# A change to a kernel

A Trainium2 kernel in raw Bass. Each change is traced through the code before it is run; then its result is given, and at the end why.

## The inputs

From the reference program:

~~~python
kernel_name = 'mk_seq_preln_d1_jaxref_r8_09df77'
_drawn_inputs = setup_inputs
def setup_inputs(seed: int=0):
    np.random.seed(seed)
    _w = jnp.asarray
    def _L0_attn_setup():
        import jax, jax.numpy as jnp
        import numpy as np
        HIDDEN = 512
        HEADS = 32
        D_K = HIDDEN // HEADS
        key = jax.random.key(seed)
        ks = jax.random.split(key, 5)
        scale = 1.0 / np.sqrt(HIDDEN)
        x = jax.random.normal(ks[0], (2, 256, HIDDEN), dtype=jnp.float32)
        w_q = jax.random.uniform(ks[1], (HIDDEN, HIDDEN), jnp.float32, -scale, scale)
        w_k = jax.random.uniform(ks[2], (HIDDEN, HIDDEN), jnp.float32, -scale, scale)
        w_v = jax.random.uniform(ks[3], (HIDDEN, HIDDEN), jnp.float32, -scale, scale)
        w_o = jax.random.uniform(ks[4], (HIDDEN, HIDDEN), jnp.float32, -scale, scale)
        return {'x': x, 'w_q': w_q, 'w_k': w_k, 'w_v': w_v, 'w_o': w_o}
    _L0_attn_in = _L0_attn_setup()
    def _L0_ffn_setup():
        import jax, jax.numpy as jnp
        import numpy as np
        import math
        SQRT7 = math.sqrt(7.0)
        EPS = 1e-05
        def int4_quant(x):
            beta = jnp.mean(jnp.abs(x), axis=-1, keepdims=True)
            x_q = jnp.clip(jnp.round(x * SQRT7 / (beta + EPS)), -8, 7)
            return x_q * (beta * SQRT7) / SQRT7
        def int8_quant(x):
            gamma = jnp.max(jnp.abs(x), axis=-1, keepdims=True)
            x_q = jnp.clip(jnp.round(x * 127.0 / (gamma + EPS)), -128, 127)
            return x_q * gamma / 127.0
        def bitlinear(x, w, scale):
            w_mean = jnp.mean(jnp.abs(w))
            w_q = jnp.clip(jnp.round(w / (w_mean + EPS)), -1.0, 1.0)
            w_eff = w_q * w_mean * scale
            return jnp.einsum('...i,oi->...o', x, w_eff)
        key = jax.random.key(seed)
        ks = jax.random.split(key, 4)
        H, I = (512, 1376)
        B, S = (2, 256)
        x = jax.random.normal(ks[0], (B, S, H), dtype=jnp.float32)
        w_gate = jax.random.uniform(ks[1], (I, H), jnp.float32, -1.0, 1.0) / np.sqrt(H)
        w_up = jax.random.uniform(ks[2], (I, H), jnp.float32, -1.0, 1.0) / np.sqrt(H)
        w_down = jax.random.uniform(ks[3], (H, I), jnp.float32, -1.0, 1.0) / np.sqrt(I)
        ones = jnp.ones((1,), jnp.float32)
        return {'x': x, 'w_gate': w_gate, 'w_up': w_up, 'w_down': w_down, 's_gate': ones, 's_up': ones, 's_down': ones}
    _L0_ffn_in = _L0_ffn_setup()
    _d = {'L0_attn_x': _L0_attn_in['x'], 'L0_attn_w_q': _L0_attn_in['w_q'], 'L0_attn_w_k': _L0_attn_in['w_k'], 'L0_attn_w_v': _L0_attn_in['w_v'], 'L0_attn_w_o': _L0_attn_in['w_o'], 'L0_ffn_w_gate': _L0_ffn_in['w_gate'], 'L0_ffn_w_up': _L0_ffn_in['w_up'], 'L0_ffn_w_down': _L0_ffn_in['w_down'], 'L0_ffn_s_gate': _L0_ffn_in['s_gate'], 'L0_ffn_s_up': _L0_ffn_in['s_up'], 'L0_ffn_s_down': _L0_ffn_in['s_down']}
    _x0 = _d['L0_attn_x']
    _d['L0_attn_x'] = jax.random.normal(jax.random.fold_in(jax.random.key(seed), 1), (2, 1024, 512), dtype=_x0.dtype)
    del _x0
    return _d
def setup_inputs(seed=0):
    import zlib
    import numpy as np
    out = dict(_drawn_inputs(seed))
    spreads = {}
    factors = {}
    for name, (base, spread) in spreads.items():
        noise = np.random.default_rng([zlib.crc32(name.encode()), seed]).standard_normal(out[name].shape)
        drawn = base * np.exp(spread * noise) if base else spread * noise
        out[name] = jnp.asarray(drawn.astype(out[name].dtype))
    for name, factor in factors.items():
        out[name] = (out[name] * factor).astype(out[name].dtype)
    return out
~~~

## The kernel

This version passes the check below. Parts that the changes do not touch are left out, as marked.

~~~python
from contextlib import ExitStack
import numpy as np
import concourse.bass as bass
from concourse import mybir
ALU = mybir.AluOpType
ACT = mybir.ActivationFunctionType
AX = mybir.AxisListType
F32 = mybir.dt.float32
BF16 = mybir.dt.bfloat16
FP16 = mybir.dt.float16
I32 = mybir.dt.int32
P = 128
BATCH, SEQ, HID = 2, 1024, 512
HEADS, DK = 32, 16
INTER = 1376
LN_EPS = 1e-5
Q_EPS = 1e-5
SQRT7 = float(np.sqrt(7.0))
MAGIC = 12582912.0
TOK = BATCH * SEQ
TILES = TOK // P
BT = SEQ // P
KT = HID // P
SH = P // DK
SUPERS = BATCH * HEADS // SH
SPB = HEADS // SH
GH = 4
HALF = 512
KEYT = SEQ // P
STEPS = 4 * KEYT
EARLY_TRANSPOSES = {8: 8, 10: 12}
AHEAD = 16
SIDE = 64
PAIRS = SH // 2
ROWS = 3 * DK
AUG = ROWS + 2
AUX_HIGH, AUX_LOW = 32768.0, 8.0
HALF_RANGE = 32768.0
EXPONENT = 0x7F800000
IT = (INTER + P - 1) // P
ILAST = INTER - (IT - 1) * P
MEAN_BANK = (3, 3, 7)
JOBS = 4 * SUPERS
UNITS = 4 * SUPERS
# ... lines 45 to 51 stand in the diff
CHAIN = (1, 0, 2)
NORM_BANK = (7, 6, 3)
CH = INTER // 4
WCOL = KT * INTER
DCOL = IT * HID
def build(nc, x, wqT, wkT, wvT, woT, wgT, wuT, wdT, s_gate, s_up, s_down, out):
    ctx = ExitStack()
    with ctx:
        def sb(name, shape, dt):
            return ctx.enter_context(nc.sbuf_tensor(name, shape, dt))
        def sem(name):
            return ctx.enter_context(nc.semaphore(name))
        parts_d = nc.dram_tensor("parts_d", [SUPERS, 2, SH, 2, DK, SEQ], FP16, kind="Internal").ap()
        att_d = nc.dram_tensor("att_d", [BATCH, 2 * DK, SH, SPB, SEQ], F32, kind="Internal").ap()
        rden_d = nc.dram_tensor("rden_d", [BATCH, SH, SPB, SEQ], F32, kind="Internal").ap()
        XV = sb("XV", [P, 4, 4096], F32)
        QK = sb("QK", [P, 2, PAIRS, 2, SEQ], FP16)
        PB = sb("PB", [P, 3, GH, HALF], F32)
        spl = sb("spl", [P, 2, 3, HALF], FP16)
        qk32 = sb("qk32", [P, 2, HALF], F32)
        Vg = sb("Vg", [P, 2, KEYT, GH, 32], F32)
        wqk = sb("wqk", [P, 2, 2, KT, HID], FP16)
        wo = sb("wo", [P, KT, HID], F32)
        OS = sb("OS", [P, 2, HALF], F32)
        tg = sb("tg", [P, KT, INTER], BF16)
        tu = sb("tu", [P, KT, INTER], BF16)
        td = sb("td", [P, IT, HID], BF16)
        ident = sb("ident", [P, P], F32)
        identb = sb("identb", [P, P], BF16)
        identh = sb("identh", [P, P], FP16)
# ... lines 82 to 90 left out
        nmb = sb("nmb", [P, 4, 2, 2, 2], FP16)
        nmT = sb("nmT", [2 * GH, 2, HALF], FP16)
# ... lines 93 to 112 left out
        def xin(t):
            return XV[:, 3, t % 4 * HID:(t % 4 + 1) * HID] if 4 <= t < 8 else PB[:, 0, t % 4]
        xnr = PB[:, 1]
# ... lines 116 to 121 left out
        DQ = DCOL // 4
# ... lines 123 to 131 left out
        num = [XV[:, 1, :].rearrange("p (g t) -> p g t", g=SPB), XV[:, 2, :].rearrange("p (g t) -> p g t", g=SPB)]
        rdn = QK[:, :, :, :, :].rearrange("p s q h t -> p (s q h t)").bitcast(F32).rearrange(
            "p (b g t) -> p b g t", b=BATCH, g=SPB)
        den = qk32[:, :, 0:256]
        xh = XV[:, 0, 0:1024].rearrange("p (s n) -> p s n", s=2)
        att = XV[:, 0, 1024:2048].rearrange("p (s g t) -> p s g t", s=2, g=SPB)
        junk = XV[:, 0, 2048:2560]
        hin = XV[:, 3, 0:2 * INTER].rearrange("p (s n) -> p s n", s=2)
        rel = XV[:, 3, 2 * INTER:2 * INTER + 2 * CH].rearrange("p (s n) -> p s n", s=2)
        xr = PB[:, 0]
        outt = PB[:, 1, 0:2]
        vgb = Vg[:, :, :, :, :].rearrange("p s k h d -> p (s k h d)").bitcast(BF16)
        xq = vgb[:, 0:1024].rearrange("p (s n) -> p s n", s=2)
        xqT = vgb[:, 1024:2048].rearrange("p (s k t) -> p s k t", s=2, k=KT)
        qi = spl[:, :, :, :].rearrange("p s a n -> p (s a n)").bitcast(BF16)[:, 0:2 * INTER].rearrange("p (s n) -> p s n", s=2)
        qiT = PB[:, 2].rearrange("p h n -> p (h n)").bitcast(BF16)[:, 0:2 * IT * P].rearrange(
            "p (s k t) -> p s k t", s=2, k=IT)
        wraw = [t[:, :, :].rearrange("p k n -> p (k n)").bitcast(F32)[:, 0:KT * HID].rearrange("p (k n) -> p k n", k=KT)
                for t in (td, tu)] + [wo[:, :, :]]
        wv = PB[:, 2].rearrange("p h n -> p (h n)").bitcast(FP16).rearrange("p (a k n) -> p a k n", a=2, k=KT)
        wpart = [wqk[:, 0], wqk[:, 1], wv]
        xparts = [XV[:, b, :].bitcast(FP16).rearrange("p (a k t) -> p a k t", a=2, k=KT) for b in range(BATCH)]
        crow = OS[0:1, :, :].bitcast(FP16).rearrange("p r n -> p (r n)").rearrange("p (r n) -> p r n", r=2)
        ps = ctx.enter_context(nc.psum_tensor("ps", [P, 8, 512], F32))
        x_in = [sem(f"x_in{r}") for r in range(8)]
        s_in, wo_in = sem("s_in"), sem("wo_in")
        raw_in = [sem(f"raw_in{w}") for w in range(3)]
        consts, ident_ok, id_zero = sem("consts"), sem("ident_ok"), sem("id_zero")
        bn_step, stats, var_ok, rs_ready = sem("bn_step"), sem("stats"), sem("var_ok"), sem("rs_ready")
        xn_ready, xt_psum, xt_copy = sem("xn_ready"), sem("xt_psum"), sem("xt_copy")
        v_psum, v_copy = sem("v_psum"), sem("v_copy")
        w_abs, w_tot, w_psum, w_fac, w_step = sem("w_abs"), sem("w_tot"), sem("w_psum"), sem("w_fac"), sem("w_step")
        w_round, w_min, w_tern = ([sem(f"{name}{w}") for w in range(3)] for name in ("w_round", "w_min", "w_tern"))
        s_psum3 = sem("s_psum3")
        job_psum, job_copy, job_split, spl_step = sem("job_psum"), sem("job_copy"), sem("job_split"), sem("spl_step")
        parts_out = [sem(f"parts_out{r}") for r in range(2)]
        k_stack, q_stack = sem("k_stack"), [sem(f"q_stack{h}") for h in range(2)]
        aux_set, aux_in = sem("aux_set"), sem("aux_in")
        wn_in, wn_sum, wn_psum, wn_tot = [sem(f"wn_in{w}") for w in range(3)], sem("wn_sum"), sem("wn_psum"), sem("wn_tot")
        wn_pow, wn_step, wn_scale, es_ready = sem("wn_pow"), sem("wn_step"), sem("wn_scale"), sem("es_ready")
        w_high, w_low, xl_ready, v_back = sem("w_high"), sem("w_low"), sem("xl_ready"), sem("v_back")
        vg_ready, vg_ones = sem("vg_ready"), sem("vg_ones")
        s_psum, s_used = sem("s_psum"), sem("s_used")
        nm_ready, nm_step, nm_parts = sem("nm_ready"), sem("nm_step"), sem("nm_parts")
        rows_psum, rows_used = sem("rows_psum"), sem("rows_used")
        nm_in = [sem(f"nm_in{r}") for r in range(2)]
        st_psum, probs, av_done = sem("st_psum"), sem("probs"), sem("av_done")
        os_copy, os_out = sem("os_copy"), [sem(f"os_out{r}") for r in range(2)]
        den_in = [sem(f"den_in{b}") for b in range(2)]
        num_in = [sem(f"num_in{b}") for b in range(2)]
        rdn_in = [sem(f"rdn_in{b}") for b in range(2)]
        den_rec, rden_out = sem("den_rec"), sem("rden_out")
        xr_in = [sem(f"xr_in{r}") for r in range(4)]
        att_ready, o_psum, x2_ready, f_stats = sem("att_ready"), sem("o_psum"), sem("x2_ready"), sem("f_stats")
        f_bn, f_var, f_rs, xh_ready, x_abs = sem("f_bn"), sem("f_var"), sem("f_rs"), sem("xh_ready"), sem("x_abs")
        q_step, xq_ready, xq_psum, xq_copy = sem("q_step"), sem("xq_ready"), sem("xq_psum"), sem("xq_copy")
        g_psum, u_psum, rel_ready, sq_ready = sem("g_psum"), sem("u_psum"), sem("rel_ready"), sem("sq_ready")
        h_ready, hm_step, hs_ready, y_ready, qi_ready = (sem("h_ready"), sem("hm_step"), sem("hs_ready"),
                                                         sem("y_ready"), sem("qi_ready"))
        qt_psum, qt_copy, d_psum, o_ready = sem("qt_psum"), sem("qt_copy"), sem("d_psum"), sem("o_ready")
        out_done = [sem(f"out_done{r}") for r in range(4)]
        scal_ok, down_zero, waits_carried = sem("scal_ok"), sem("down_zero"), sem("waits_carried")
        block = ctx.enter_context(nc.Block())
        def own_wait(eng, semaphore, value):
            eng.wait_ge(semaphore, value)
            eng.sem_inc(waits_carried, 1)
        def first(n, limit):
            return isinstance(n, int) and n < limit
        def step_items(step):
            found = []
            for j in range(4):
                n = (step + AHEAD) * 4 + j
                found.append((n // SUP_ITEMS, n % SUP_ITEMS // UNIT_ITEMS, n % UNIT_ITEMS))
            return found
        def item_at(sup, unit, k):
# ... lines 207 to 214 stand in the diff
            return AV_BANK + (n + 1) % 2
        def job_in(unit):
            n = unit + JOBS_AHEAD
            return n if 0 <= unit and n < JOBS else None
        def tile_bank(t):
            return t % 4 if t < BT else 6 + t % 2
        def pe_tile_transpose(pe, t):
            pe.wait_ge(xn_ready, t + 1)
            back = 4 if t < BT else 2
            if t == BT:
                pe.wait_ge(job_copy, JOBS_AHEAD)
            elif t >= back:
                pe.wait_ge(xt_copy, t - back + 1)
                pe.wait_ge(xl_ready, t - back + 1)
            for k in range(KT):
                last = nc.tensor.transpose(ps[:, tile_bank(t), k * P:(k + 1) * P], xnr[:, t % 4, k * P:(k + 1) * P], ident[:])
            last.then_inc(xt_psum, 1)
        PRODUCTS = ((0, 0), (0, 1), (1, 0))
        def pe_tile_values(pe, t, k):
            if k == 0:
                if t == 0:
                    pe.wait_ge(w_low, 3)
                    pe.wait_ge(scal_ok, 1)
                if t in (0, 4, 8, 12):
                    pe.wait_ge(xt_copy, t + 4)
                    pe.wait_ge(xl_ready, t + 4)
                if t >= 2:
                    pe.wait_ge(v_copy, t - 1)
            for m, (a, b) in enumerate(PRODUCTS):
                last = nc.tensor.matmul(ps[:, 4 + t % 2, :], xparts[t // BT][:, a, k, t % BT * P:(t % BT + 1) * P],
                                        wv[:, b, k, :], start=(k == 0 and m == 0), stop=(k == KT - 1 and m == 2))
            if k == KT - 1:
                last.then_inc(v_psum, 1)
        def pe_mean(pe, w):
            pe.wait_ge(w_tot, w + 1)
            if w == 0:
                pe.wait_ge(wn_tot, 3)
            elif w == 1:
                pe.wait_ge(w_fac, 1)
            nc.tensor.matmul(ps[:, MEAN_BANK[w], 8 * w:8 * w + 1], ones[:], wtot[:, w:w + 1], start=True, stop=True)\
                .then_inc(w_psum, 1)
        def pe_norm(pe, w):
            pe.wait_ge(wn_sum, CHAIN.index(w) + 1)
            nc.tensor.matmul(ps[:, NORM_BANK[w], w:w + 1], ones[:], sqsum[:, w:w + 1], start=True, stop=True)\
                .then_inc(wn_psum, 1)
        def pe_job(pe, n, m):
            sup, qk, half = job_of(n)
# ... lines 262 to 268 stand in the diff
                    pe.wait_ge(xt_copy, 4 + 4 * half)
                    pe.wait_ge(xl_ready, 4 + 4 * half)
                    if n >= 2:
                        pe.wait_ge(job_copy, n - 1)
            group = sup % SPB
            last = nc.tensor.matmul(ps[:, job_bank(n), :], wqk[:, qk, a, k, group * P:(group + 1) * P],
# ... lines 275 to 280 stand in the diff
            set_, half = unit // 2, unit % 2
            at = item_at(sup, unit, k)
            if k == 0:
                if unit == 0:
                    pe.wait_ge(k_stack, sup * 64 + 64)
                if unit < 2:
                    pe.wait_ge(q_stack[half], sup * 64 + 64)
            if at < S_BANKS:
                pe.wait_ge(xt_copy, BT)
                pe.wait_ge(xl_ready, BT)
            else:
                pe.wait_ge(s_used, at - S_BANKS + 1)
            rows = slice(side * SIDE, side * SIDE + ROWS)
            nc.tensor.matmul(ps[:, at % S_BANKS, :],
                             QK[rows, sup % 2, 2 * set_ + p, 0, half * HALF + qt * P:half * HALF + (qt + 1) * P],
                             QK[rows, sup % 2, 2 * set_ + p, 1, kh * HALF:(kh + 1) * HALF],
                             start=True, stop=True).then_inc(s_psum, 1)
        def pe_max_rows(pe, unit):
            pe.wait_ge(nm_parts, unit + 1)
# ... lines 300 to 310 stand in the diff
            last.then_inc(rows_psum, 1)
# ... lines 312 to 318 stand in the diff
                if sup == 0 and unit == 0:
# ... lines 320 to 329 stand in the diff
        def pe_av(pe, sup, step):
            unit, kt = step // KEYT, step % KEYT
            set_, at = unit // 2, sup * 4 + unit
            pe.wait_ge(probs, sup * 4 * STEPS + (4 * step + 4))
# ... lines 334 to 347 stand in the diff
            def item(step, j):
                ahead, unit, k = step_items(step)[j]
                if not (last and ahead):
# ... lines 351 to 376 stand in the diff
            pe.wait_ge(att_ready, t + 1)
            if not first(t, 1):
                pe.wait_ge(x2_ready, t)
            for g in range(SPB):
                last = nc.tensor.matmul(ps[:, 0, :], att[:, r % 2, g, :], wo[:, g, :],
                                        start=(g == 0), stop=(g == SPB - 1))
            last.then_inc(o_psum, 1)
        def pe_xq_transpose(pe, t, r):
            pe.wait_ge(xq_ready, t + 1)
            if not first(t, 2):
                pe.wait_ge(qt_copy, (t - 1) * 2)
            dst = ps[:, 1, :].bitcast(BF16)
            for k in range(KT):
                last = nc.tensor.transpose(dst[:, k * P:(k + 1) * P], xq[:, r % 2, k * P:(k + 1) * P], identb[:])
            last.then_inc(xq_psum, 1)
        def pe_gate_up(pe, t, r):
            pe.wait_ge(xq_copy, t + 1)
            for c in range(4):
                n = t * 4 + c
                for w, bank, ready, used in ((tg, 2, g_psum, rel_ready), (tu, 4, u_psum, h_ready)):
                    if not first(n, 2):
                        pe.wait_ge(used, n - 1)
                    for k in range(KT):
                        last = nc.tensor.matmul(ps[:, bank + c % 2, 0:CH], xqT[:, r % 2, k, :],
                                                w[:, k, c * CH:(c + 1) * CH], start=(k == 0), stop=(k == KT - 1))
                    last.then_inc(ready, 1)
        def pe_inner_transpose(pe, t, r):
            pe.wait_ge(qi_ready, t + 1)
            if not first(t, 1):
                pe.wait_ge(qt_copy, t * 2)
            for k in range(IT):
                n = P if k < IT - 1 else ILAST
                dst = ps[:, 6, :].bitcast(BF16)[0:n, k * P:(k + 1) * P] if k < 8 else \
                    ps[:, 1, :].bitcast(BF16)[0:n, (k - 4) * P:(k - 3) * P]
                last = nc.tensor.transpose(dst, qi[:, r % 2, k * P:k * P + n], identb[:])
                if k in (7, IT - 1):
                    last.then_inc(qt_psum, 1)
        def pe_down(pe, t, r):
# ... lines 415 to 417 left out
            for k in range(IT):
                n = P if k < IT - 1 else ILAST
                last = nc.tensor.matmul(ps[:, 7, :], qiT[0:n, r % 2, k, :], td[0:n, k, :],
                                        start=(k == 0), stop=(k == IT - 1))
            last.then_inc(d_psum, 1)
        def positions(eng, one):
            def at(p, r):
                def tile(delta):
                    t = p + delta
                    return (t, (r + delta) % 4) if not isinstance(t, int) or 0 <= t < TILES else None
# ... lines 428 to 440 left out
        def _(pe):
# ... lines 442 to 451 left out
            for n in range(JOBS_AHEAD):
                for m in range(3 * KT):
                    pe_job(pe, n, m)
                if n == 0:
                    pe.wait_ge(xt_copy, BT)
                    pe.wait_ge(xl_ready, BT)
                    pe_norm(pe, 2)
                if n == 3:
                    pe.wait_ge(s_in, 48)
                    nc.tensor.matmul(ps[:, 4, 0:3], ones[0:1, :], srow[:], start=True, stop=True).then_inc(s_psum3, 1)
            pe_mean(pe, 0)
            pe.wait_ge(ident_ok, 3)
            item = 0
            def items(n):
                for k in range(item, item + n):
                    pe_scores(pe, 0, k // UNIT_ITEMS, k % UNIT_ITEMS)
                return item + n
            for t in range(TILES):
# ... lines 470 to 472 left out
                for k in range(KT):
                    pe_tile_values(pe, t, k)
                    item = items(1)
                    if item == 44:
                        pe_max_rows(pe, 0)
                if t == 4:
                    pe_mean(pe, 1)
            for sup in range(SUPERS):
                pe_superunit(pe, sup, sup == SUPERS - 1)
            pe.wait_ge(os_copy, UNITS)
            pe.wait_ge(s_used, SUP_ITEMS * SUPERS)
            pe.wait_ge(rows_used, UNITS)
            pe.wait_ge(wo_in, 64)
            for w in range(3):
                pe.wait_ge(w_tern[w], 4)
            pe.wait_ge(w_fac, 3)
            def one(tile):
                stage(tile, 0, lambda t, r: pe_gate_up(pe, t, r))
                stage(tile, -1, lambda t, r: pe_inner_transpose(pe, t, r))
                stage(tile, 2, lambda t, r: pe_attention_out(pe, t, r))
                stage(tile, 1, lambda t, r: pe_xq_transpose(pe, t, r))
                stage(tile, -1, lambda t, r: pe_down(pe, t, r))
            positions(pe, one)
        def act_tile_copy(act, t):
            b = t // BT
            if t == BT:
                act.wait_ge(w_tern[0], 4)
                act.wait_ge(w_tern[1], 4)
            act.wait_ge(xt_psum, t + 1)
            nc.scalar.activation(xparts[b][:, 0, :, t % BT * P:(t % BT + 1) * P],
                                 ps[:, tile_bank(t), :].rearrange("p (k t) -> p k t", k=KT), ACT.Copy, scale=X_SCALE)\
                .then_inc(xt_copy, 1)
        def act_value_copy(act, t):
            act.wait_ge(v_psum, t + 1)
            if t == 0:
                act.wait_ge(v_back, 1)
            if t == 4:
                act.wait_ge(w_tern[0], 1)
            nc.scalar.activation(XV[:, 3 - t // BT, t % BT * HID:(t % BT + 1) * HID], ps[:, 4 + t % 2, :], ACT.Copy,
                                 scale=vback[:, 1:2])\
                .then_inc(v_copy, 1)
        def act_job(act, n):
# ... lines 515 to 521 stand in the diff
            nc.scalar.activation(wpart[w][:, 0].bitcast(BF16), wraw[w], ACT.Square, accum_out=sqsum[:, w:w + 1])\
                .then_inc(wn_sum, 1)
        def act_weights(act, w, c, n):
            act.wait_ge(wn_scale, CHAIN.index(w) + 1)
            act.wait_ge(wn_sum, CHAIN.index(w) + 1)
            nc.scalar.activation(wpart[w][:, 0, :, c:c + n], wraw[w][:, :, c:c + n], ACT.Copy, scale=wscale[:, w:w + 1])\
                .then_inc(w_high, 1)
        def wsum_first(w, q):
            return q == (GATE_ORDER[0] if w == 0 else 0)
        def act_abs(act, w, q):
            if w == 1 and q == 0:
                act.wait_ge(w_low, 4)
            if wsum_first(w, q):
                act.wait_ge(raw_in[w], 16 * (4, 1, 5)[w])
                if w == 2:
                    act.wait_ge(down_zero, 1)
            nc.scalar.activation(ternq(w, q), raw(w, q), ACT.Abs, accum_out=wsum[:, w, q:q + 1]).then_inc(w_abs, 1)
        def act_round(act, w, q):
            if wsum_first(w, q):
                act.wait_ge(consts, 3)
                act.wait_ge(w_fac, w + 1)
            act.wait_ge(w_abs, 4 * w + 4)
            nc.scalar.activation(raw(w, q), raw(w, q), ACT.Identity, bias=magic[:], scale=wrec[:, w:w + 1])\
                .then_inc(w_round[w], 1)
        exp_reg = nc.scalar.alloc_register("exp_reg")
        def act_exp(act, sup, step, i):
            n = sup * 4 * STEPS + 4 * step + i
            at = sup * STEPS + step
# ... lines 550 to 565 stand in the diff
                at, r = sup * 4 + step // KEYT, step % KEYT
                if r == 2 and at + 1 < UNITS:
                    act_rows(act, at + 1)
                act_exp(act, sup, step, 0)
# ... lines 570 to 579 stand in the diff
                act_sums(act, UNITS - 1)
        def act_abs_x(act, t, r):
            act.wait_ge(xh_ready, t + 1)
            if not first(t, 2):
                act.wait_ge(xq_ready, t - 1)
            if not first(t, 1):
                act.wait_ge(x_abs, t)
            nc.scalar.activation(junk, xh[:, r % 2, :], ACT.Abs, accum_out=bsum[:, r % 2:r % 2 + 1]).then_inc(x_abs, 1)
        def act_xq_copy(act, t, r):
            act.wait_ge(xq_psum, t + 1)
            if not first(t, 2):
                act.wait_ge(u_psum, (t - 1) * 4)
            nc.scalar.activation(xqT[:, r % 2].rearrange("p k t -> p (k t)"), ps[:, 1, :].bitcast(BF16)[:, 0:HID],
                                 ACT.Copy).then_inc(xq_copy, 1)
        def act_gate(act, t, r):
            for c in range(4):
                n = t * 4 + c
                act.wait_ge(g_psum, n + 1)
                if not first(n, 2):
                    act.wait_ge(h_ready, n - 1)
                nc.scalar.activation(rel[:, c % 2, :], ps[:, 2 + c % 2, 0:CH], ACT.Relu,
                                     scale=agu[:, r % 2, 0:1]).then_inc(rel_ready, 1)
                act.wait_ge(rel_ready, n + 1)
                nc.scalar.activation(rel[:, c % 2, :], rel[:, c % 2, :], ACT.Square).then_inc(sq_ready, 1)
        def act_inner_round(act, t, r):
            act.wait_ge(hs_ready, t + 1)
            nc.scalar.activation(hin[:, r % 2, :], hin[:, r % 2, :], ACT.Identity, bias=magic[:],
                                 scale=hm[:, r % 2, 5:6]).then_inc(y_ready, 1)
        def act_inner_copy(act, t, r):
# ... lines 609 to 611 left out
            nc.scalar.activation(qiT[:, r % 2, 0:8, :].rearrange("p k t -> p (k t)"), ps[:, 6, :].bitcast(BF16),
                                 ACT.Copy).then_inc(qt_copy, 1)
            act.wait_ge(qt_psum, t * 2 + 2)
            src = ps[:, 1, :].bitcast(BF16)
            nc.scalar.activation(qiT[:, r % 2, 8:10, :].rearrange("p k t -> p (k t)"), src[:, 4 * P:6 * P], ACT.Copy)
            nc.scalar.activation(qiT[0:ILAST, r % 2, 10, :], src[0:ILAST, 6 * P:7 * P], ACT.Copy).then_inc(qt_copy, 1)
        @block.scalar
        def _(act):
# ... lines 620 to 632 left out
            act_job(act, 0)
            act_abs(act, 0, GATE_ORDER[0])
            act_job(act, 1)
            act_abs(act, 0, GATE_ORDER[1])
            act_job(act, 2)
            act_abs(act, 0, GATE_ORDER[2])
            act_weights(act, 2, 0, HID)
            act_job(act, 3)
            act_abs(act, 0, GATE_ORDER[3])
            act_job(act, 4)
            act_weights(act, 1, 256, 256)
            act_job(act, 5)
            act_round(act, 0, GATE_ORDER[0])
            act_round(act, 0, GATE_ORDER[1])
            for t in range(TILES):
# ... lines 648 to 706 left out
        def dve_factor(dve, w):
            dve.wait_ge(w_psum, w + 1)
            nc.vector.tensor_scalar(wmean[:, w:w + 1], ps[:, MEAN_BANK[w], 8 * w:8 * w + 1], 1.0 / (INTER * HID), None, ALU.mult)\
# ... lines 710 to 715 left out
            nc.vector.reciprocal(wrec[:, w:w + 1], wrec[:, w:w + 1]).then_inc(w_fac, 1)
        def dve_total_squares(dve, w):
            c = CHAIN.index(w)
            dve.wait_ge(wn_psum, c + 1)
            nc.vector.tensor_scalar(sqtot[:, w:w + 1], ps[:, NORM_BANK[w], w:w + 1], 1e-30, None, ALU.max).then_inc(wn_tot, 1)
# ... lines 721 to 742 left out
        def dve_weights(dve, w, c, n, order):
            dve.wait_ge(w_high, order)
            nc.vector.scalar_tensor_tensor(out=wpart[w][:, 1, :, c:c + n], in0=wraw[w][:, :, c:c + n], scalar=wscale[:, w:w + 1],
                                           in1=wpart[w][:, 0, :, c:c + n], op0=ALU.mult, op1=ALU.subtract).then_inc(w_low, 1)
        def dve_tile_rest(dve, t):
            dve.wait_ge(xt_copy, t + 1)
            high = xparts[t // BT][:, 0, :, t % BT * P:(t % BT + 1) * P]
            nc.vector.scalar_tensor_tensor(out=xparts[t // BT][:, 1, :, t % BT * P:(t % BT + 1) * P],
                                           in0=ps[:, tile_bank(t), :].rearrange("p (k t) -> p k t", k=KT), scalar=X_SCALE,
                                           in1=high, op0=ALU.mult, op1=ALU.subtract).then_inc(xl_ready, 1)
        def dve_round(dve, w, q):
            if q == 0:
                dve.wait_ge(w_fac, w + 1)
# ... lines 756 to 762 left out
        def dve_max(dve, sup, unit, k):
            qt, p, side, kh = item_of(k)
            idx = qt * 4 + side * 2 + p
# ... lines 766 to 770 left out
            nc.vector.tensor_reduce(mx[:, v % 2, idx, kh:kh + 1], ps[:, at % S_BANKS, :], AX.X, ALU.max).then_inc(s_used, 1)
            if k == UNIT_ITEMS - 1:
# ... lines 773 to 792 left out
        def dve_x2(dve, t, r):
            dve.wait_ge(o_psum, t + 1)
            dve.wait_ge(xr_in[r], xr_count(t, r))
            nc.vector.tensor_tensor(xr[:, r, :], ps[:, 0, :], xr[:, r, :], ALU.add).then_inc(x2_ready, 1)
# ... lines 797 to 827 left out
        def dve_inner(dve, t, r):
            for c in range(4):
# ... lines 830 to 834 left out
                nc.vector.tensor_tensor(hin[:, r % 2, c * CH:(c + 1) * CH], ps[:, 4 + c % 2, 0:CH], rel[:, c % 2, :],
# ... lines 836 to 861 left out
        def dve_out(dve, t, r):
# ... lines 863 to 865 left out
            nc.vector.scalar_tensor_tensor(out=outt[:, r % 2, :], in0=ps[:, 7, :], scalar=hm[:, r % 2, 6:7],
# ... lines 867 to 870 left out
        def _(dve):
# ... lines 872 to 906 left out
            nc.vector.tensor_copy(scal[:], ps[:, 4, 0:3]).then_inc(scal_ok, 1)
# ... lines 908 to 913 left out
            for k in range(4 * AHEAD):
                dve_max(dve, 0, k // UNIT_ITEMS, k % UNIT_ITEMS)
# ... lines 916 to 953 left out
        def pool_split_job(pool, n):
            s = n % 2
            own_wait(pool, job_copy, n + 1)
            if n >= 2:
                own_wait(pool, parts_out[s], 32 * (n // 2))
            cast(spl[:, s, 0, :], qk32[:, s, :]).then_inc(spl_step, 1)
            own_wait(pool, spl_step, n + 1)
            nc.gpsimd.tensor_tensor(spl[:, s, 1, :], qk32[:, s, :], spl[:, s, 0, :], ALU.subtract).then_inc(job_split, 1)
# ... lines 962 to 978 left out
        def pool_values(pool, sup, set_, batch, group):
# ... lines 980 to 984 left out
            src = src[:, :, bass.ds(group * P + set_ * 64, 64)].rearrange("p k (h d) -> p k h d", h=GH)
            nc.gpsimd.tensor_copy(Vg[:, set_, :, :, 0:DK], src).then_inc(vg_ready, 1)
        def pool_superunit(pool, sup, batch, group, nbatch, ngroup, last):
            for step in range(0, STEPS, KEYT):
                at = sup * 4 + step // KEYT
                if at + 1 < UNITS:
                    pool_split_max(pool, (at + 1) // 4, (at + 1) % 4)
                if job_in(at - 1):
                    pool_split_job(pool, job_in(at - 1))
                if step == 0:
                    own_wait(pool, av_done, sup * STEPS)
                    pool_values(pool, sup, 1, batch, group)
# ... lines 997 to 1003 left out
        def pool_att(pool, t, r):
# ... lines 1005 to 1007 left out
            else:
                b, at = t // 8, (t % 8) * P
                flat = XV[:, 1:3, :].rearrange("p a n -> p (a n)")
                a = flat[:, bass.ds(b * 4096, 4096)].rearrange("p (g t) -> p g t", g=SPB)[:, :, bass.ds(at, P)]
                flat = rdn.rearrange("p b g t -> p (b g t)")
                d = flat[:, bass.ds(b * 4096, 4096)].rearrange("p (g t) -> p g t", g=SPB)[:, :, bass.ds(at, P)]
# ... lines 1014 to 1030 left out
        def _(pool):
# ... lines 1032 to 1053 left out
            g.memset(Vg[:, :, :, :, :], 1.0).then_inc(vg_ones, 1)
# ... lines 1055 to 1065 left out
            for job in range(1, JOBS_AHEAD):
# ... lines 1067 to 1074 left out
            own_wait(pool, v_copy, TILES)
            for sup in range(SUPERS):
                pool_superunit(pool, sup, sup // SPB, sup % SPB, (sup + 1) // SPB, (sup + 1) % SPB, sup == SUPERS - 1)
# ... lines 1078 to 1081 left out
        def sp_parts_out(sp, n):
            sup, qk, half = job_of(n)
            sp.wait_ge(job_split, n + 1)
            for part in range(2):
                dst = parts_d[sup, qk, :, part, :, half * HALF:(half + 1) * HALF]
                sp.dma_start(dst, spl[:, n % 2, part, :]).then_inc(parts_out[n % 2], 16)
        def sp_stack(sp, sup, qk, start, n, landed):
            heads = parts_d[sup, qk].rearrange("(p s) a d t -> s (a d) p t", s=2)
            for side in range(2):
                at = side * SIDE
                high, both = heads[side, 0:DK, :, start:start + n], heads[side, :, :, start:start + n]
                for first_row, src in ((0, high), (DK, both)) if qk == 0 else ((0, both), (2 * DK, high)):
                    rows = src.shape[0]
                    sp.dma_start(QK[at + first_row:at + first_row + rows, sup % 2, :, qk, start:start + n], src)\
# ... lines 1096 to 1102 left out
        def sp_stack_q(sp, sup, half):
            sp.wait_ge(parts_out[half], sup * 64 + 64)
            sp_stack(sp, sup, 0, half * HALF, HALF, q_stack[half])
        def sp_aux_rows(sp, buf):
            sp.wait_ge(aux_set, 2)
            for side in range(2):
                for r in range(2):
                    row = side * SIDE + ROWS + r
                    sp.dma_start(QK[row:row + 1, buf, :, 1, :],
                                 crow[:, r, :].unsqueeze(1).broadcast_to([1, PAIRS, SEQ])).then_inc(aux_in, 16)
        def sp_max_rows(sp, at):
            sup, unit = at // 4, at % 4
            set_, half = unit // 2, unit % 2
            sp.wait_ge(rows_used, at + 1)
            for side in range(2):
                row = side * SIDE + ROWS
                sp.dma_start(QK[row:row + 2, sup % 2, 2 * set_:2 * set_ + 2, 0, half * HALF:(half + 1) * HALF],
                             nmT[side * GH:(side + 1) * GH, at % 2, :]).then_inc(nm_in[half], 16)
        def sp_sums_out(sp, at):
            unit, batch, group = at % 4, at // 4 // SPB, at // 4 % SPB
            gl, half = unit // 2, unit % 2
            dst = att_d[batch, :, gl * GH:(gl + 1) * GH, group, half * HALF:(half + 1) * HALF]
            sp.wait_ge(os_copy, at + 1)
            sp.dma_start(dst.rearrange("x h t -> h x t"), OS[:, at % 2, :]).then_inc(os_out[at % 2], 16)
        def sp_superunit(sp, sup, last):
            for unit in range(4):
                at = sup * 4 + unit
                n = job_in(at - 1)
# ... lines 1131 to 1134 left out
                if at + 1 < UNITS:
# ... lines 1136 to 1148 left out
            if last:
                sp_sums_out(sp, UNITS - 1)
# ... lines 1151 to 1156 left out
        def sp_rdn_in(sp, b):
            sp.wait_ge(rden_out, 16 * b + 16)
            for g in range(SPB):
# ... lines 1160 to 1163 left out
        def sp_tail_loads(sp):
# ... lines 1165 to 1167 left out
            for g in range(SPB):
                sp.dma_start(wo[:, g, :], woT[g * P:(g + 1) * P, :].rearrange("(h d) n -> d h n", d=DK)).then_inc(wo_in, 16)
            for r in range(2):
                sp.wait_ge(os_out[r], 32 * SPB + 16)
            sp_den_in(sp, 0)
        def sp_down_loads(sp):
            w = wdT[0:(IT - 1) * P, :].rearrange("(k p) n -> p k n", p=P)
            half = 2 * DQ
            for s, c0 in ((0, 0), (3, half)):
                k0, off = c0 // HID, c0 % HID
                dst, src_k, c = XV[:, s, 0:half], k0, 0
                if off:
                    sp.dma_start(dst[:, 0:HID - off], w[:, k0, off:HID]).then_inc(raw_in[2], 16)
                    c, src_k = HID - off, k0 + 1
                n = min((half - c) // HID, IT - 1 - src_k)
                sp.dma_start(dst[:, c:c + n * HID].rearrange("p (k n) -> p k n", n=HID), w[:, src_k:src_k + n, :])\
                    .then_inc(raw_in[2], 16)
                c, src_k = c + n * HID, src_k + n
                if src_k < IT - 1:
                    sp.dma_start(dst[:, c:half], w[:, src_k, 0:half - c]).then_inc(raw_in[2], 16)
                else:
                    sp.dma_start(dst[0:ILAST, c:half], wdT[(IT - 1) * P:, :]).then_inc(raw_in[2], 16)
        @block.sync
        def _(sp):
# ... lines 1192 to 1212 left out
            sp.dma_start(raw_u.rearrange("p (k n) -> p k n", k=KT), wuT.rearrange("(k p) n -> p k n", p=P))\
# ... lines 1214 to 1257 left out
            for r in range(4):
                sp.wait_ge(out_done[r], 4 * TILES)
# ... lines 1260 to 1278 left out
~~~

## The check

Each version is built for the chip and then run in the instruction-level simulator with its race detector on. The run must end, and the outputs must be finite and agree with the reference within bounds. A version can fail by a data race, a semaphore race, a deadlock, NaN or inf, wrong values, a read of memory that it has not written, or a refusal by the build. The simulator fills memory that was never written with NaN and refuses most reads of bytes that still belong to an earlier tile.

## Change 1, to the kernel above

~~~diff
--- before.py
+++ after.py
@@ -45,7 +45,8 @@
 UNIT_ITEMS = 32
 SUP_ITEMS = 4 * UNIT_ITEMS
 JOBS_AHEAD = 6
-S_BANKS, T_BANK, T_BANKS, AV_BANK = 3, 3, 3, 6
+S_BANKS, T_BANK, T_BANKS, AV_BANK, JOB_BANK = 3, 3, 3, 6, 7
+JOB_HALVES = (0, 0, 4, 7, 11, 14, 18, 21, 24)
 X_SCALE = 1024.0
 W_SCALE = 16.0
 GATE_ORDER = (3, 2, 0, 1)
@@ -207,8 +208,19 @@
             return sup * SUP_ITEMS + unit * UNIT_ITEMS + k
         def item_of(k):
             return k // 8, k // 4 % 2, 1 - k % 2, k // 2 % 2
-        def av_bank(unit):
-            return AV_BANK + unit % 2
+        def ring_of_scores(n):
+            return n + ((n - 8) // UNIT_ITEMS + 1 if n >= 8 else 0)
+        def ring_of_rows(unit):
+            return (unit - 1) * (UNIT_ITEMS + 1) + 8
+        def pe_ring_free(pe, q):
+            q -= T_BANKS
+            if q < 0:
+                return
+            before = (q - 8) // (UNIT_ITEMS + 1) + 1 if q >= 8 else 0
+            if q >= 8 and (q - 8) % (UNIT_ITEMS + 1) == 0:
+                pe.wait_ge(rows_used, before + 1)
+            else:
+                pe.wait_ge(probs, q - before + 1)
         def job_of(n):
             return n // 4, 1 - n % 4 // 2, n % 2
         def job_bank(n):
@@ -262,7 +274,8 @@
             k, (a, b) = m // 3, PRODUCTS[m % 3]
             if m == 0:
                 if n >= JOBS_AHEAD:
-                    pe.wait_ge(rows_used, n - JOBS_AHEAD + 2)
+                    pe.wait_ge(rows_used, 1)
+                    pe.wait_ge(job_copy, n)
                     pe.wait_ge(w_low, 5)
                 else:
                     pe.wait_ge(w_low, 2 - qk)
@@ -275,6 +288,19 @@
                                     xparts[sup // SPB][:, b, k, half * HALF:(half + 1) * HALF],
                                     start=(m == 0), stop=(m == 3 * KT - 1))
             if m == 3 * KT - 1:
+                last.then_inc(job_psum, 1)
+        def pe_job_half(pe, n, m):
+            sup, qk, half = job_of(n)
+            k, (a, b) = m // 6, PRODUCTS[m // 2 % 3]
+            if m == 0:
+                pe.wait_ge(rows_used, 1)
+                pe.wait_ge(job_copy, n)
+                pe.wait_ge(w_low, 5)
+            group, rows = sup % SPB, slice(m % 2 * SIDE, m % 2 * SIDE + SIDE)
+            last = nc.tensor.matmul(ps[:, JOB_BANK, :], wqk[rows, qk, a, k, group * P:(group + 1) * P],
+                                    xparts[sup // SPB][rows, b, k, half * HALF:(half + 1) * HALF],
+                                    start=(m == 0), stop=(m == 6 * KT - 1))
+            if m == 6 * KT - 1:
                 last.then_inc(job_psum, 1)
         def pe_scores(pe, sup, unit, k):
             qt, p, side, kh = item_of(k)
@@ -300,11 +326,11 @@
             if unit == 0:
                 pe.wait_ge(xt_copy, TILES)
                 pe.wait_ge(xl_ready, TILES)
-            elif unit == 1:
-                pe.wait_ge(rows_used, 1)
+                bank = JOB_BANK
             else:
-                pe.wait_ge(os_copy, unit - 1)
-            dst = ps[0:2 * GH, av_bank(unit + (1 if unit == 0 else 0)), :].bitcast(FP16)
+                pe_ring_free(pe, ring_of_rows(unit))
+                bank = T_BANK + ring_of_rows(unit) % T_BANKS
+            dst = ps[0:2 * GH, bank, :].bitcast(FP16)
             for qt in range(4):
                 last = nc.tensor.transpose(dst[:, qt * P:(qt + 1) * P],
                                            nmb[:, qt, :, :, :].rearrange("p s a h -> p (s a h)"), identh[:])
@@ -312,7 +338,7 @@
         def pe_scoresT(pe, sup, step, i):
             unit, kt = step // KEYT, step % KEYT
             set_, half = unit // 2, unit % 2
-            side, p = i // 2, i % 2
+            side, p = i % 2, i // 2
             n = sup * 4 * STEPS + 4 * step + i
             if kt == 0 and i == 0:
                 pe.wait_ge(nm_in[half], sup * 64 + 32 * (set_ + 2))
@@ -320,10 +346,9 @@
                     pe.wait_ge(aux_in, 128)
                     pe.wait_ge(v_copy, TILES)
                     pe.wait_ge(w_fac, 2)
-            if n >= T_BANKS:
-                pe.wait_ge(probs, n - T_BANKS + 1)
+            pe_ring_free(pe, ring_of_scores(n))
             rows = slice(side * SIDE, side * SIDE + AUG)
-            nc.tensor.matmul(ps[:, T_BANK + n % T_BANKS, :],
+            nc.tensor.matmul(ps[:, T_BANK + ring_of_scores(n) % T_BANKS, :],
                              QK[rows, sup % 2, 2 * set_ + p, 1, kt * P:(kt + 1) * P],
                              QK[rows, sup % 2, 2 * set_ + p, 0, half * HALF:(half + 1) * HALF],
                              start=True, stop=True).then_inc(st_psum, 1)
@@ -334,14 +359,14 @@
             if kt == 0:
                 if unit % 2 == 0:
                     pe.wait_ge(vg_ready, sup * 2 + (set_ + 1))
-                if job_in(at - 1):
-                    pe.wait_ge(job_copy, job_in(at - 1) + 1)
-                if at > 0:
-                    pe.wait_ge(rows_used, at + 1)
-                if at == UNITS - 1:
-                    pe.wait_ge(w_fac, 3)
+                if at == 0:
+                    pe.wait_ge(job_copy, JOBS_AHEAD)
+                    pe.wait_ge(xt_copy, TILES)
+                    pe.wait_ge(xl_ready, TILES)
+                else:
+                    pe.wait_ge(os_copy, at)
             for h in range(GH):
-                last = nc.tensor.matmul(ps[32 * h:32 * h + 32, av_bank(at), :], Vg[:, set_, kt, h, :],
+                last = nc.tensor.matmul(ps[32 * h:32 * h + 32, AV_BANK, :], Vg[:, set_, kt, h, :],
                                         PB[:, (sup * STEPS + step) % 3, h, :], start=(kt == 0), stop=(kt == KEYT - 1))
             last.then_inc(av_done, 1)
         def pe_superunit(pe, sup, last):
@@ -351,26 +376,44 @@
                     pe_scores(pe, sup + ahead, unit, k)
             for step in range(STEPS):
                 at, r = sup * 4 + step // KEYT, step % KEYT
-                item(step, 0)
-                pe_scoresT(pe, sup, step, 0)
-                if job_in(at) and r >= 2:
-                    for m in range(2 * r - 4, 2 * r - 2):
-                        pe_job(pe, job_in(at), m)
-                item(step, 1)
-                item(step, 2)
-                pe_scoresT(pe, sup, step, 1)
-                pe_scoresT(pe, sup, step, 2)
+                todo = list(range(JOB_HALVES[r], JOB_HALVES[r + 1])) if job_in(at) else []
+                def piece():
+                    if todo:
+                        pe_job_half(pe, job_in(at), todo.pop(0))
+                if todo and todo[0] % 2:
+                    item(step, 0)
+                    pe_scoresT(pe, sup, step, 0)
+                    piece()
+                    item(step, 1)
+                    pe_scoresT(pe, sup, step, 1)
+                    piece()
+                    item(step, 2)
+                    pe_scoresT(pe, sup, step, 2)
+                    piece()
+                    item(step, 3)
+                    pe_scoresT(pe, sup, step, 3)
+                    piece()
+                else:
+                    pe_scoresT(pe, sup, step, 0)
+                    item(step, 0)
+                    piece()
+                    pe_scoresT(pe, sup, step, 1)
+                    item(step, 1)
+                    piece()
+                    pe_scoresT(pe, sup, step, 2)
+                    item(step, 2)
+                    piece()
+                    pe_scoresT(pe, sup, step, 3)
+                    item(step, 3)
+                    piece()
+                if last and step == 20:
+                    pe_mean(pe, 2)
                 if step > 0:
                     pe_av(pe, sup, step - 1)
                 elif sup > 0:
                     pe_av(pe, sup - 1, STEPS - 1)
-                item(step, 3)
-                pe_scoresT(pe, sup, step, 3)
                 if r == 1 and at + 1 < UNITS:
                     pe_max_rows(pe, at + 1)
-                if last and step == 20:
-                    pe.wait_ge(rows_used, UNITS)
-                    pe_mean(pe, 2)
             if last:
                 pe_av(pe, sup, STEPS - 1)
         def pe_attention_out(pe, t, r):
@@ -515,7 +558,8 @@
             act.wait_ge(job_psum, n + 1)
             if n >= 2:
                 act.wait_ge(job_split, n - 1)
-            nc.scalar.activation(qk32[:, n % 2, :], ps[:, job_bank(n), :], ACT.Copy,
+            bank = job_bank(n) if n < JOBS_AHEAD else JOB_BANK
+            nc.scalar.activation(qk32[:, n % 2, :], ps[:, bank, :], ACT.Copy,
                                  scale=1.0 / (X_SCALE * W_SCALE)).then_inc(job_copy, 1)
         def act_squares(act, w):
             act.wait_ge(wn_in[w], 16)
@@ -550,16 +594,17 @@
             act.wait_ge(st_psum, n + 1)
             if i == 0 and at >= 3:
                 act.wait_ge(av_done, at - 2)
-            nc.scalar.activation(PB[:, at % 3, 2 * (i % 2) + i // 2, :], ps[:, T_BANK + n % T_BANKS, :],
+            nc.scalar.activation(PB[:, at % 3, i, :], ps[:, T_BANK + ring_of_scores(n) % T_BANKS, :],
                                  ACT.Exp, scale=exp_reg).then_inc(probs, 1)
         def act_sums(act, at):
             act.wait_ge(av_done, KEYT * (at + 1))
             act.wait_ge(os_out[at % 2], 16 * (at // 2 + 1))
-            nc.scalar.activation(OS[:, at % 2, :], ps[:, av_bank(at), :], ACT.Copy).then_inc(os_copy, 1)
+            nc.scalar.activation(OS[:, at % 2, :], ps[:, AV_BANK, :], ACT.Copy).then_inc(os_copy, 1)
         def act_rows(act, at):
             act.wait_ge(rows_psum, at + 1)
             act.wait_ge(nm_in[at % 2], 32 * (at // 2 + 1))
-            nc.scalar.activation(nmT[:, at % 2, :], ps[0:2 * GH, av_bank(at + (1 if at == 0 else 0)), :].bitcast(FP16)[:, 0:HALF],
+            bank = T_BANK + ring_of_rows(at) % T_BANKS if at else JOB_BANK
+            nc.scalar.activation(nmT[:, at % 2, :], ps[0:2 * GH, bank, :].bitcast(FP16)[:, 0:HALF],
                                  ACT.Copy).then_inc(rows_used, 1)
         def act_superunit(act, sup, last):
             for step in range(STEPS):
@@ -570,10 +615,10 @@
                 act_exp(act, sup, step, 1)
                 if r == 0 and job_in(at - 1):
                     act_job(act, job_in(at - 1))
-                if r == 1 and at > 0:
-                    act_sums(act, at - 1)
                 act_exp(act, sup, step, 2)
                 act_exp(act, sup, step, 3)
+                if r == 0 and at > 0:
+                    act_sums(act, at - 1)
                 if last and step in (12, 14, 16, 18):
                     act_abs(act, 2, (step - 12) // 2)
             if last:
~~~

### Trace

1. The hunks in order.
- Constants: adds `JOB_BANK` 7 and `JOB_HALVES`.
- `av_bank` goes. `ring_of_scores`, `ring_of_rows` and `pe_ring_free` arrive, over banks 3 to 5 with `probs` and `rows_used`.
- `pe_job`: its waits for n >= 6 change. The new `pe_job_half` splits each product into two 64-row contractions into bank 7.
- `pe_max_rows`: unit 0 goes to bank 7, later units to a ring slot.
- `pe_scoresT`: side and p swap roles in i; bank and wait come from the ring.
- `pe_av`: always bank 6, waiting on `os_copy`.
- `pe_superunit`: new interleaving; `pe_mean(pe, 2)` moves and loses its `rows_used` wait.
- ACT: job bank, PB index, the ring bank in exp, bank 6 in sums, the rows bank, and `act_sums` moved to r == 0.

2. Sizes. SH = 128/16 = 8, so SUPERS = 64/8 = 8, UNITS = 32, KEYT = 8 and STEPS = 32. Scores per superunit are 4*32 = 128, so n runs 0 to 1023, 32 per unit.

3. Do the ring positions match the issue order? For n = 0..7 the positions are 0..7. Rows of unit 1 take (1-1)*33+8 = 8. n = 8 gives 8+1 = 9. In code, `if r == 1 and at + 1 < UNITS: pe_max_rows(pe, at + 1)` follows scores 4..7 of the unit, so position 8 is issued in its place. In the middle, n = 39 gives 39+0+1 = 40, rows of unit 2 take 41, and n = 40 gives 40+2 = 42. Positions and program order agree.

4. Is each slot's release counted correctly? Rows of unit 1 at 8 look back to 5: `probs` >= 6, and exp of n = 5 is the sixth. n = 9 at 10 looks back to 7: `probs` >= 8. n = 10 at 11 looks back to 8: before = 1, (8-8)%33 = 0, so `rows_used` >= 2. That is units 0 and 1, the latter issued by ACT at r == 2 before exp of n = 8. Early and middle trips are sound.

5. What of the last unit? For at = 31 the guard `at + 1 < UNITS` is false, so no rows are issued, yet `ring_of_scores` still skips a position. n = 1000 gives 1000 + 992//32 + 1 = 1032, so position 1031 = 31*33+8 has no occupant. n = 1002 has position 1002 + 994//32 + 1 = 1002+31+1 = 1034. `pe_ring_free` makes q = 1031; before = 1023//33 + 1 = 32; 1023 % 33 = 0. The wait is `pe.wait_ge(rows_used, before + 1)`, thus 33.

6. Can `rows_used` reach 33? Its printed increment is in `act_rows`, once per call. `if r == 2 and at + 1 < UNITS: act_rows(act, at + 1)` makes calls for units 1 to 31, and unit 0 has one call, in lines left out. Total 32. The tail's `pe.wait_ge(rows_used, UNITS)` and the last `sp_max_rows` wait, at+1 = 32, fit that total. No printed line gives a thirty-third.

7. Is n = 1002 really issued? Superunit 7: 896 + 4*step + i = 1002 gives step 26, i = 2. `pe_scoresT(pe, sup, step, 2)` appears in both branches. Here job_in(31) is None, `todo` is empty, and the else branch runs it. TensorE is stuck there. ACT then waits for `st_psum` >= 1003 in exp of n = 1002, and DVE, Pool and SP wait for the tail. Nothing on another queue would add to `rows_used`, so the stop does not depend on timing.

8. Could something fail before step 26 of the last superunit? Bank 6 first: `pe_av` for unit at waits for `os_copy` >= at at kt = 0, issued in step r = 1. `act_sums(at-1)` is at r = 0 after exp 3, needing `av_done` 8*at, which PE gives at the end of the r = 0 step, after all four scores. ACT's exps at r = 0 need those scores and, at i == 0, an `av_done` count that PE gives in an earlier step, so there is no cycle. For at = 0, `job_copy` 6, `xt_copy` 16 and `xl_ready` 16 cover earlier users.

9. Bank 7: unit 0's rows wait for `xt_copy` and `xl_ready` at TILES, and the first late job waits for `rows_used` >= 1. Later jobs wait for `job_copy` >= n, so job n-1 is out of the bank. `JOB_HALVES` steps are 0,4,3,4,3,4,3,3, none above the four `piece()` calls, total 24 = 6*KT. The last half therefore lands by r = 7, and ACT's `act_job` at the next r == 0 reads it before exp 2.

10. Job halves write bank 7 from partitions 0-63 and 64-127 in turn, which are different row tiles. The Trainium skill's PSUM page warns that two row tiles writing one bank at the same time collide. Between halves stand two matmuls: with an even start, piece (side 0), scoresT 1 (side 1), item 1 (side 0), piece (side 1). The middle side-0 matmul needs the same rows as the first piece, and matmuls start and finish in program order. With an odd start, at todo[0] = 7, the order item/scoresT swaps and keeps the same property: piece side 1, item 1 side 0, scoresT 1 side 1, piece side 0. The sides alternate as intended; some doubt remains about the array's tail, since no semaphore separates the halves. `start` applies only at m == 0, so sums are added correctly. Late jobs stop at unit 25, before `last` drops any item.

11. PB order: formerly index 2*(i%2)+i//2 with p = i%2 and side = i//2, that is 2p+side. Now i = 2*(i//2)+i%2 = 2p+side. Same head order for `pe_av`.

12. `pe_mean(pe, 2)` at step 20 writes bank 7, whose last job, 31, was copied in unit 26. `w_tot` needs the ACT absolutes of steps 12 to 18, which precede. ACT's step 18 exps need scores already issued and an `av_done` count that PE gives in an earlier step, so this does not block.

13. Weighing. The ring formula reserves a rows slot in unit 31 that nobody fills, and score 1002 waits for `rows_used` 33 against a total of 32. That is certain on every schedule. The only rival is a row-tile conflict in bank 7, which the side alternation appears to close. The forecast is a hang near the end of the last superunit.

Verdict before the run: it deadlocks (chance of passing: 3 in 100).

### Result

The version failed with a data race.

~~~text
PsumBankConflict: PSUM bank conflict (core 0): PE WRITE(ps) and the earlier PE WRITE(ps) both use PSUM bank 7, partitions 0-31, and nothing orders them: the earlier instruction is PE instruction #413 and engine PE is only synchronized with PE instructions through #408. PSUM collision: two Tensor Engine matmuls from different row tiles (stationary operands at SBUF partitions 0 and 64, tiling mode 64x128) write the same PSUM bank quadrant (partitions 0-127 and 0-127) without ordering. The PE array runs different row tiles of one tiling mode concurrently; on trn2 this is NRT error 1004 (PSUM_COLLISION) at 4 or more fp32 columns per matmul and silently wrong sums at 1-2 columns.
Prior Instruction I-649 :  PE Matmult wait:S[w_low]>=5 out=[dt.float32@ps_set+3584:[[4096, 128], [1, 512]]] in=[dt.float16@XV_set:[[32768, 64], [1, 512]], dt.float16@wqk_set+128:[[8192, 64], [1, 128]]] start_tensor_calc=True stop_tensor_calc=False tile_size=(64, 128) tile_position=(0, 0) 
Current Instruction I-654 :  PE Matmult out=[dt.float32@ps_set+3584:[[4096, 128], [1, 512]]] in=[dt.float16@XV_set+2097152:[[32768, 64], [1, 512]], dt.float16@wqk_set+524416:[[8192, 64], [1, 128]]] start_tensor_calc=False stop_tensor_calc=False tile_size=(64, 128) tile_position=(64, 0) 
~~~

## Trying a fix

The message names two TensorE writes to bank 7, I-649 and I-654, with stationary operands at SBUF partitions 0 and 64. They are `pe_job_half` with m = 0 and m = 1 of job 6. The added line `slice(m % 2 * SIDE, m % 2 * SIDE + SIDE)` alternates the row tile, while all 24 halves write `JOB_BANK`. The intervening `pe_scoresT` and `pe_scores` matmuls only queue up; PE is synchronized through #408, short of #413, so step 10's reliance on alternation fails. Every half needs a wait for its predecessor's completion; a semaphore on the halves keeps the split and interleaving. Job boundaries already have `job_copy`. Separately, steps 5 to 7 hold: score 1002 waits for `rows_used` 33 against 32. Position 1031 is empty, so that wait must go.

~~~diff
--- before.py
+++ after.py
@@ -164,5 +164,5 @@
         w_abs, w_tot, w_psum, w_fac, w_step = sem("w_abs"), sem("w_tot"), sem("w_psum"), sem("w_fac"), sem("w_step")
         w_round, w_min, w_tern = ([sem(f"{name}{w}") for w in range(3)] for name in ("w_round", "w_min", "w_tern"))
-        s_psum3 = sem("s_psum3")
+        s_psum3, half_psum = sem("s_psum3"), sem("half_psum")
         job_psum, job_copy, job_split, spl_step = sem("job_psum"), sem("job_copy"), sem("job_split"), sem("spl_step")
         parts_out = [sem(f"parts_out{r}") for r in range(2)]
@@ -219,5 +219,6 @@
             before = (q - 8) // (UNIT_ITEMS + 1) + 1 if q >= 8 else 0
             if q >= 8 and (q - 8) % (UNIT_ITEMS + 1) == 0:
-                pe.wait_ge(rows_used, before + 1)
+                if before < UNITS:
+                    pe.wait_ge(rows_used, before + 1)
             else:
                 pe.wait_ge(probs, q - before + 1)
@@ -297,4 +298,6 @@
                 pe.wait_ge(job_copy, n)
                 pe.wait_ge(w_low, 5)
+            else:
+                pe.wait_ge(half_psum, (n - JOBS_AHEAD) * (6 * KT - 1) + m)
             group, rows = sup % SPB, slice(m % 2 * SIDE, m % 2 * SIDE + SIDE)
             last = nc.tensor.matmul(ps[:, JOB_BANK, :], wqk[rows, qk, a, k, group * P:(group + 1) * P],
@@ -303,4 +306,6 @@
             if m == 6 * KT - 1:
                 last.then_inc(job_psum, 1)
+            else:
+                last.then_inc(half_psum, 1)
         def pe_scores(pe, sup, unit, k):
             qt, p, side, kh = item_of(k)
~~~

Each job gives 23 increments before its last half, so half m of job n waits for 23*(n-6)+m, exactly the halves issued before it. No wait looks forward. Score 1002 needs no wait: its bank's last user is score 997, and score 1001 already waited for `probs` 1000. The remaining risks are one more semaphore and left-out lines on SP, Pool or DVE that relied on the removed `rows_used` waits. A pass is likelier than not. Chance of passing: 80 in 100.

The patched version passed the check.

The passing run bears out both repairs together, the half waits and the guard; the guard `if before < UNITS:` was not run alone, and the patched version was not run on a chip. The `half_psum` waits cure the conflict but give up any overlap between successive halves. "Every half needs a wait" holds for alternating sides only: with all m of one side first, `pe_job_half` would need one wait per job, at the change of side.

## Why change 1 failed

The rule is in the Trainium skill's PSUM page: different row tiles may not write one PSUM bank at the same time, and software must order them. Before the change `pe_job` contracted all 128 rows, so a job had one row tile.

Concurrent writes would harm a chip. Whether the side-0 score between the two reported halves keeps them apart there was not run.

The trace in hindsight. Step 10 went wrong. It found the hazard and then closed it on "matmuls start and finish in program order", with a same-side matmul between the halves. The Trainium skill's TensorE page pairs that order with starts about 4 ns apart across row tiles, so ordered starts and ends do not exclude overlapping writes. Its own remark "no semaphore separates the halves" should have been the finding.

Steps 5 to 7 hold, with a total of 32 that counts unit 0's `act_rows` call in left-out lines. That hang was not run, since the conflict comes at step 1 of superunit 0, and the patched version removes the wait. Step 13 ranked it first because step 10 had dismissed the earlier fault.

When matmuls from different row tiles of one tiling mode write the same quadrants of one PSUM bank, as 64-row halves of a split contraction do, look for a completion wait or an explicit drain at each change of row tile; program order and a matmul placed between are neither.
